# A change to a kernel

A Trainium2 kernel in raw Bass. Each change is traced through the code before it is run; then its result is given, and at the end why.

## The inputs

The reference program's inputs, by name, type and shape:

~~~text
L0_attn_hidden_states: float32 [8, 512, 128]
L0_attn_W_in: float32 [128, 256]
L0_attn_W_xproj: float32 [128, 40]
L0_attn_W_dt: float32 [8, 128]
L0_attn_b_dt: float32 [128]
L0_attn_A_log: float32 [128, 16]
L0_attn_D: float32 [128]
L0_attn_W_out: float32 [256, 128]
L0_attn_K_x: float32 [128, 1, 4]
L0_attn_b_x: float32 [128]
L0_attn_K_z: float32 [128, 1, 4]
L0_attn_b_z: float32 [128]
L0_ffn_router_w: float32 [16, 128]
L0_ffn_bias: float32 [16]
L0_ffn_gate_w: float32 [16, 128, 128]
L0_ffn_up_w: float32 [16, 128, 128]
L0_ffn_down_w: float32 [16, 128, 128]
L0_ffn_sh_gate_w: float32 [128, 256]
L0_ffn_sh_up_w: float32 [128, 256]
L0_ffn_sh_down_w: float32 [256, 128]
~~~

## The kernel

This version passes the check below. Parts that the changes do not touch are left out, as marked.

~~~python
import numpy as np
import concourse.bass as bass
from concourse import mybir
from contextlib import ExitStack
FP32 = mybir.dt.float32
F32R = mybir.dt.float32r
BF16 = mybir.dt.bfloat16
ALU = mybir.AluOpType
ACT = mybir.ActivationFunctionType
AX = mybir.AxisListType
P = 128
D = 128
BATCH, SEQ = 8, 512
TT = SEQ // P
E, NSH = 16, 2
NE = E + NSH
GROUPS, TOP_EXPERTS, TOP_GROUPS = 4, 4, 2
EPG = E // GROUPS
ROUTE_SCALE = 2.5
NS, RANK, TAPS = 16, 8, 4
EPS = 1e-5
LAG = 3
PARTS = 3
PAIRS = NS // 2
LOG1P = ((1.009357526868805, 1.1060679102671753), (-0.08225465651132796, 3.2574848537500833),
         (-1.4247416849819245, 2.7021171047885773), (-2.3216944609803276, 0.4324090385033215))
LOG1P_SCALE = 0.00523258431847857
LN_STEPS = 2 * TT + 1
def run(pieces):
    for _ in pieces:
        pass
class Steps:
    def __init__(self, eng, sem, base):
        self.eng, self.sem, self.base, self.n = eng, sem, base, 0
    def do(self, ins):
        ins.then_inc(self.sem, 1)
        self.n += 1
    def settle(self):
        self.eng.wait_ge(self.sem, self.base + self.n)
    def settle_apart(self):
        self.settle()
        self.eng.sem_inc(self.sem, 1)
        self.n += 1
def program(nc, x_in, w_in, w_xproj, w_dt, b_dt, a_log, d_skip, w_out, k_x, b_x, k_z, b_z,
            router_w, route_bias, gate_w, up_w, down_w, sh_gate_w, sh_up_w, sh_down_w, out):
    ctx = ExitStack()
    with ctx:
        def sb(name, shape, dt=FP32):
            return ctx.enter_context(nc.sbuf_tensor(name, shape, dt))
        def sem(name):
            return ctx.enter_context(nc.semaphore(name))
# ... lines 52 to 63 left out
        bank = [ctx.enter_context(nc.psum_tensor(f"bank{n}", [P, 2, SEQ], FP32)) for n in range(4)]
        router_sb = sb("router_sb", [P, E])
        bias_sb = sb("bias_sb", [P, TT, E])
        sel_e_row = sb("sel_e_row", [P, E], BF16)
        sel_n_row = sb("sel_n_row", [P, 2 * NS], BF16)
        sel_e = sb("sel_e", [P, E, P], BF16)
        before = sb("before", [P, GROUPS, GROUPS])
# ... lines 71 to 96 left out
        comb = sb("comb", [P, TT, E])
        rest = sb("rest", [P, TT, E])
        w_in_sb = sb("w_in_sb", [P, 2, P])
        taps_row = sb("taps_row", [P, 2, P, TAPS])
        w_tap = sb("w_tap", [P, 2, TAPS, P])
        w_xp = sb("w_xp", [P, RANK + 2 * NS])
        w_xp_t = sb("w_xp_t", [RANK, P])
        w_dt_sb = sb("w_dt_sb", [RANK, P])
# ... lines 105 to 109 left out
        d_sb = sb("d_sb", [P, 1])
        a_log_sb = sb("a_log_sb", [P, NS])
        a_neg = sb("a_neg", [P, NS])
        log_consts = sb("log_consts", [P, 2 * len(LOG1P)])
        sel_n = sb("sel_n", [P, 2 * NS, P], BF16)
        x_pad = sb("x_pad", [P, SEQ + TAPS - 1])
        u = [sb(f"u{n}", [P, SEQ]) for n in range(2)]
        z = [sb(f"z{n}", [P, SEQ]) for n in range(2)]
        delta = [sb(f"delta{n}", [P, SEQ]) for n in range(2)]
        du = [sb(f"du{n}", [P, SEQ]) for n in range(2)]
        bc_parts = [sb(f"bc_parts{n}", [P, SEQ], BF16) for n in range(2)]
        y_sb = sb("y_sb", [P, SEQ])
        setup = Setup(nc, ctx, dict(locals()))
# ... lines 123 to 125 left out
class Setup:
    CHUNKS = [(0, NSH), (NE - LAG, NE), (NSH, 6), (6, 10), (10, NE - LAG)]
    DVE_CHUNKS = 3
    SELECTS = 2 * (1 + PARTS)
    def __init__(self, nc, ctx, m):
        self.nc, self.m = nc, m
        def sem(name):
            return ctx.enter_context(nc.semaphore(name))
        self.x_first, self.x_rest = sem("x_first"), sem("x_rest")
        self.router_loaded, self.small_loaded = sem("router_loaded"), sem("small_loaded")
        self.experts_loaded = [sem(f"experts_loaded{n}") for n in range(len(self.CHUNKS))]
        self.idents, self.halves, self.selects = sem("idents"), sem("halves"), sem("selects")
        self.zeroed, self.consts = sem("zeroed"), sem("consts")
        self.selectors_done, self.edges, self.lo_pool = sem("selectors_done"), sem("edges"), sem("lo_pool")
        self.hi_done, self.lo_done, self.taps_done = sem("hi_done"), sem("lo_done"), sem("taps_done")
        self.xp_pe, self.xp_act, self.a_step = sem("xp_pe"), sem("xp_act"), sem("a_step")
# ... lines 142 to 170 left out
    def wait_small(self, eng):
        eng.wait_ge(self.small_loaded, self.small)
    def pool_first(self, pool):
        nc, m = self.nc, self.m
        for v in (m["ident"], m["ident_bf"]):
            nc.gpsimd.memset(v[:], 0.0).then_inc(self.idents, 1)
        nc.gpsimd.memset(m["before"][:], 1.0).then_inc(self.idents, 1)
        nc.gpsimd.memset(m["minus_half"][:], -0.5).then_inc(self.halves, 1)
        pool.wait_ge(self.idents, 3)
        for v in (m["ident"], m["ident_bf"]):
            nc.gpsimd.affine_select(out=v[:], in_=v[:], compare_op=ALU.not_equal, fill=1.0, base=0,
                                    pattern=[[-1, P]], channel_multiplier=1).then_inc(self.idents, 1)
        nc.gpsimd.affine_select(out=m["before"][:], in_=m["before"][:], compare_op=ALU.is_gt, fill=0.0, base=0,
                                pattern=[[1, GROUPS], [-1, GROUPS]], channel_multiplier=0).then_inc(self.idents, 1)
        pool.wait_ge(self.halves, 1)
    def pool_zeros(self, pool):
        nc, m = self.nc, self.m
        for v in (m["act_hi"][:].bitcast(FP32), m["act_lo"][:].bitcast(FP32)):
            nc.gpsimd.memset(v, 0.0).then_inc(self.zeroed, 1)
    def pool_second(self, pool):
        nc, m = self.nc, self.m
        steps = Steps(pool, self.selects, 0)
        for v in (m["sel_e_row"], m["sel_n_row"]):
            steps.do(nc.gpsimd.memset(v[:], 0.0))
        for part in range(PARTS):
            steps.settle()
            for v, rows in ((m["sel_e_row"], E), (m["sel_n_row"], 2 * NS)):
                steps.do(nc.gpsimd.affine_select(out=v[:], in_=v[:], compare_op=ALU.not_equal, fill=1.0,
                                                 base=-part * rows, pattern=[[-1, rows]], channel_multiplier=1))
        steps.settle()
        assert steps.n == self.SELECTS
        for v in (m["x_pad"][:, 0:1], m["x_pad"][:, SEQ + 1:SEQ + TAPS - 1], m["bc_parts"][0][:],
                  m["bc_parts"][1][:], m["u"][1][:], m["z"][1][:], m["y_sb"][:]):
            nc.gpsimd.memset(v, 0.0).then_inc(self.edges, 1)
        for n in range(self.DVE_CHUNKS, len(self.CHUNKS)):
            self.low_part(nc.gpsimd, pool, n, self.lo_pool)
        self.wait_small(pool)
        for h in range(2):
            for k in range(TAPS):
                nc.gpsimd.tensor_tensor(m["w_tap"][:, h, k, :], m["w_in_sb"][:, h, :], m["taps_row"][:, h, :, k],
                                        ALU.mult).then_inc(self.taps_done, 1)
    def act_high_parts(self, ae, chunks):
        for n in chunks:
            a, b = self.CHUNKS[n]
            ae.wait_ge(self.experts_loaded[n], 48)
            self.nc.scalar.activation(self.m["w_hi"][:, a:b], self.m["stage"][:, a:b], ACT.Copy
                                      ).then_inc(self.hi_done, 1)
    def act_selector(self, ae, name, rows):
        m = self.m
        ae.wait_ge(self.selects, self.SELECTS)
        self.nc.scalar.activation(m[name][:], m[f"{name}_row"][:].unsqueeze(2).broadcast_to([P, rows, P]),
                                  ACT.Copy).then_inc(self.selectors_done, 1)
    def low_part(self, engine, queue, n, done):
        a, b = self.CHUNKS[n]
        flat = lambda v: v[:, a:b].rearrange("p e n c -> p (e n c)")
        queue.wait_ge(self.hi_done, n + 1)
        engine.tensor_tensor(flat(self.m["w_lo"]), flat(self.m["stage"]),
                             flat(self.m["w_hi"]).bitcast(FP32), ALU.subtract).then_inc(done, 1)
    def dve_low_parts(self, dve, chunks):
        for n in chunks:
            self.low_part(self.nc.vector, dve, n, self.lo_done)
    def pe_wait_parts(self, pe, k):
        for n, (a, _) in enumerate(self.CHUNKS):
            if n == 1:
                a = 0
            if k == a and n < self.DVE_CHUNKS:
                pe.wait_ge(self.lo_done, n + 1)
            elif k == a:
                pe.wait_ge(self.lo_pool, n + 1 - self.DVE_CHUNKS)
    def dve_zeros(self, dve):
        nc, m = self.nc, self.m
        zero = Steps(dve, self.consts, 0)
        for v in (m["x_sb"][:, 0], m["x_sb"][:, BATCH + 1:], m["c_parts"][:]):
            zero.do(nc.vector.memset(v, 0.0))
        zero.do(nc.vector.memset(m["same_tile"][:], 1.0))
        for n, (a, b) in enumerate(LOG1P):
            if n == len(LOG1P) - 1:
                b *= LOG1P_SCALE
            zero.do(nc.vector.memset(m["log_consts"][:, 2 * n:2 * n + 1], a))
            zero.do(nc.vector.memset(m["log_consts"][:, 2 * n + 1:2 * n + 2], b))
# ... lines 251 to 253 left out
    def pe_delta_weight(self, pe, bank):
        nc, m = self.nc, self.m
        self.wait_small(pe)
        nc.tensor.transpose(bank[0:RANK, 0, 0:P], m["w_xp"][:, 0:RANK], m["ident"][:, :]).then_inc(self.xp_pe, 1)
        pe.wait_ge(self.xp_act, 1)
        nc.tensor.matmul(bank[:, 1, 0:P], m["w_xp_t"][:, :], m["w_dt_sb"][:, :], start=True,
                         stop=True).then_inc(self.xp_pe, 1)
    def act_delta_weight(self, ae, bank):
        nc, m = self.nc, self.m
        ae.wait_ge(self.xp_pe, 1)
        nc.scalar.activation(m["w_xp_t"][:, :], bank[0:RANK, 0, 0:P], ACT.Copy).then_inc(self.xp_act, 1)
        ae.wait_ge(self.xp_pe, 2)
        nc.scalar.activation(m["w_delta"][:, :], bank[:, 1, 0:P], ACT.Copy).then_inc(self.xp_act, 1)
    def act_decay_rates(self, ae):
        nc, m = self.nc, self.m
        nc.scalar.activation(m["a_neg"][:, :], m["a_log_sb"][:, :], ACT.Exp).then_inc(self.a_step, 1)
        ae.wait_ge(self.a_step, 1)
        nc.scalar.mul(m["a_neg"][:, :], m["a_neg"][:, :], -1.0).then_inc(self.a_step, 1)
        ae.wait_ge(self.a_step, 2)
def norm_stats(nc, steps, x_sb, slot, stats, mean_var, var_eps, ready):
    for t in range(TT):
        steps.do(nc.vector.bn_stats(stats[:, t, :], x_sb[:, slot, t, :]))
    yield
    steps.settle_apart()
    for t in range(TT):
        steps.do(nc.vector.bn_aggr(mean_var[:, t, :], stats[:, t, :]))
    steps.settle()
    nc.vector.tensor_scalar(var_eps[:, :], mean_var[:, :, 1], EPS, None, ALU.add).then_inc(ready, 1)
    yield
def norm_apply(nc, x_sb, slot, xn, mean_var, rstd, done):
    for t in range(TT):
        nc.vector.tensor_scalar(xn[:, t, :], x_sb[:, slot, t, :], mean_var[:, t, 0:1], rstd[:, t:t + 1],
                                ALU.subtract, ALU.mult).then_inc(done, 1)
def moe_phase(nc, ctx, tag, m, setup, out):
    (x_sb, ident, ident_bf, w_hi, w_lo, xn, stats, mean_var, var_eps, rstd, minus_half, bank, router_sb,
     bias_sb, sel_e, before, same_tile, xt, sg, act, act_hi, act_lo, out_t, c_t, c_parts, th,
     score, biased, pair_sum, g_score, g_ge, g_gt, g_rank, g_in, masked, top8, above, tied, n_above, tie_at,
     picked, total, comb, rest) = (m[n] for n in (
         "x_sb ident ident_bf w_hi w_lo xn stats mean_var var_eps rstd minus_half bank router_sb bias_sb "
         "sel_e before same_tile xt sg act act_hi act_lo out_t c_t c_parts th score biased "
         "pair_sum g_score g_ge g_gt g_rank g_in masked top8 above tied n_above tie_at picked total comb "
         "rest").split())
    h_bank, u_bank, c_bank = (bank[n] for n in range(3))
    acc, misc = bank[3][:, 0, :], bank[3][:, 1, :]
    misc_bf = misc.bitcast(BF16)
    def sem(name):
        return ctx.enter_context(nc.semaphore(f"{tag}_{name}"))
# ... lines 301 to 309 left out
    xt_ready, xt_copied, logits_ready, tanh_ready = (
        sem("xt_ready"), sem("xt_copied"), sem("logits_ready"), sem("tanh_ready"))
    parts_ready, ct_ready, ct_copied, x_split = (
        sem("parts_ready"), sem("ct_ready"), sem("ct_copied"), sem("x_split"))
    norm_step, route_step, stored = sem("norm_step"), sem("route_step"), sem("stored")
    ROUTE_STEPS = 34
    with (nc.sbuf_tensor(f"{tag}_x_hi", [P, 2, SEQ], F32R) as x_hi,
          nc.sbuf_tensor(f"{tag}_x_lo", [P, 2, SEQ], F32R) as x_lo, nc.Block() as block):
        @block.sync
        def _(sp):
            if setup:
                setup.load(sp)
            if out is not None:
                rows = out.rearrange("b (t p) d -> b p t d", p=P)
                with sp.Fori(0, BATCH) as i:
                    sp.wait_ge(x_added, i + 2)
                    sp.dma_start(rows[i], x_sb[:, i + 1]).then_inc(stored, 16)
                sp.wait_ge(stored, 16 * BATCH)
        @block.gpsimd
        def _(pool):
            def norm_root(r):
                pool.wait_ge(var_ready, r + 1)
                nc.gpsimd.tensor_tensor(rstd[:, :], var_eps[:, :], minus_half[:, :], ALU.pow).then_inc(rstd_ready, 1)
            if setup:
                setup.pool_first(pool)
                setup.pool_zeros(pool)
            norm_root(0)
            if setup:
                setup.pool_second(pool)
            with pool.Fori(0, BATCH // 2) as turn:
                for q in range(2):
                    i = turn * 2 + q
                    for k in range(NE):
                        if k == 3:
                            norm_root(i + 1)
                        g = i * NE + k
                        pool.wait_ge(hi_ready, g + 1)
                        nc.gpsimd.tensor_tensor(act_lo[:, k % 3], act[:, k % 2], act_hi[:, k % 3].bitcast(FP32),
                                                ALU.subtract).then_inc(lo_ready, 1)
        @block.scalar
        def _(ae):
            nc.scalar.preload_act_table_set("silu_and_others")
            def copy_xt(r):
                ae.wait_ge(xt_ready, r + 1)
                nc.scalar.activation(xt[:, :], misc, ACT.Copy).then_inc(xt_copied, 1)
            def tanh(r):
                ae.wait_ge(logits_ready, r + 1)
                nc.scalar.activation(th[:].rearrange("p t e -> p (t e)"), misc[:, 0:TT * E], ACT.Tanh,
                                     scale=0.5).then_inc(tanh_ready, 1)
            def read_acc(i):
                nc.scalar.activation(out_t[:, :], acc, ACT.Copy, scale=0.5).then_inc(acc_read, 1)
            copy_xt(0)
            if setup:
                setup.act_high_parts(ae, [0])
            tanh(0)
            if setup:
                setup.act_high_parts(ae, [1])
                setup.act_selector(ae, "sel_e", E)
                setup.act_high_parts(ae, [2, 3, 4])
                setup.act_selector(ae, "sel_n", 2 * NS)
            with ae.Fori(0, BATCH // 2) as turn:
                for q in range(2):
                    i = turn * 2 + q
                    for k in range(NE):
                        g = i * NE + k
                        if k == 1:
                            ae.wait_ge(ct_ready, i + 1)
                            nc.scalar.activation(c_t[:, :], misc_bf[:, 0:SEQ], ACT.Copy).then_inc(ct_copied, 1)
                        ae.wait_ge(h_ready, g + 1)
                        ae.wait_ge(act_ready, g + 1)
                        nc.scalar.activation(sg[:, k % 2], h_bank[:, k % 2], ACT.Silu).then_inc(sg_ready, 1)
                        for j in ([k - 1] if k else []) + ([k] if k == NE - 1 else []):
                            ae.wait_ge(act_ready, i * NE + j + 3)
                            ae.wait_ge(down_done, i * NE + j + LAG - 1)
                            nc.scalar.activation(act_hi[:, j % 3], act[:, j % 2], ACT.Copy).then_inc(hi_ready, 1)
                        if k == LAG - 1:
                            ae.wait_ge(down_done, i * NE + LAG + 1)
                            read_acc(i)
                        if k == 6:
                            ae.wait_ge(x_split, 2 * i + 2)
                            copy_xt(i + 1)
                        if k == 8:
                            tanh(i + 1)
            if setup:
                setup.act_delta_weight(ae, c_bank)
            ae.wait_ge(down_done, BATCH * NE + LAG + 1)
            ae.wait_ge(ot_ready, BATCH)
            read_acc(BATCH)
        @block.vector
        def _(dve):
            dve.sem_inc(sg_ready, 2)
            dve.sem_inc(w_done, 2)
            dve.sem_inc(act_ready, 2)
            dve.sem_inc(lo_ready, LAG)
            dve.sem_inc(down_done, 1)
            def stats_of(r, slot):
                steps = Steps(dve, norm_step, r * LN_STEPS)
                return norm_stats(nc, steps, x_sb, slot, stats, mean_var, var_eps, var_ready)
            def apply_to(r, slot):
                dve.wait_ge(rstd_ready, r + 1)
                norm_apply(nc, x_sb, slot, xn, mean_var, rstd, xn_ready)
            def route(r, first=False):
                s = Steps(dve, route_step, r * ROUTE_STEPS)
                flat = lambda a: a[:].rearrange("p t e -> p (t e)")
                grouped = lambda a: a[:].rearrange("p t (g e) -> p (t g) e", g=GROUPS)
                gs = g_score[:].rearrange("p t g -> p (t g)")
                dve.wait_ge(tanh_ready, r + 1)
                s.do(nc.vector.tensor_scalar(flat(score), flat(th), 0.5, 0.5, ALU.mult, ALU.add))
                s.settle()
                s.do(nc.vector.tensor_tensor(flat(biased), flat(score), flat(bias_sb), ALU.add))
                s.settle()
                yield
                b4, at = grouped(biased), 0
                for gap in range(1, EPG):
                    n = EPG - gap
                    s.do(nc.vector.tensor_tensor(pair_sum[:, :, at:at + n], b4[:, :, 0:n], b4[:, :, gap:EPG],
                                                 ALU.add))
                    at += n
                s.settle()
                s.do(nc.vector.tensor_reduce(gs, pair_sum[:], AX.X, ALU.max))
                s.settle()
                yield
                other = g_score[:].unsqueeze(2).broadcast_to([P, TT, GROUPS, GROUPS])
                own = g_score[:].unsqueeze(3).broadcast_to([P, TT, GROUPS, GROUPS])
# ... lines 434 to 436 left out
                s.do(nc.vector.tensor_tensor(g_ge[:], g_ge[:],
                                             before[:].unsqueeze(1).broadcast_to([P, TT, GROUPS, GROUPS]),
                                             ALU.mult))
                s.settle()
                s.do(nc.vector.tensor_tensor(g_ge[:], g_ge[:], g_gt[:], ALU.max))
                s.settle()
                s.do(nc.vector.tensor_reduce(g_rank[:], g_ge[:].rearrange("p t g h -> p (t g) h"), AX.X, ALU.add))
                s.settle()
                yield
                s.do(nc.vector.tensor_scalar(g_in[:], g_rank[:], float(TOP_GROUPS), None, ALU.is_lt))
                s.settle()
                g_in_e = g_in[:].unsqueeze(2).broadcast_to([P, TT * GROUPS, EPG])
                s.do(nc.vector.tensor_tensor(grouped(masked), grouped(biased), g_in_e, ALU.mult))
                s.settle()
                s.do(nc.vector.scalar_tensor_tensor(grouped(masked), g_in_e, -1.0, grouped(masked),
                                                    ALU.add, ALU.add))
                yield
                s.settle_apart()
                for t in range(TT):
                    s.do(nc.vector.max(top8[:, t, :], masked[:, t, :]))
                s.settle()
                yield
                fourth = top8[:, :, TOP_EXPERTS - 1:TOP_EXPERTS].broadcast_to([P, TT, E])
                s.do(nc.vector.tensor_tensor(above[:], masked[:], fourth, ALU.is_gt))
                s.do(nc.vector.tensor_tensor(tied[:], masked[:], fourth, ALU.is_equal))
                s.settle()
                s.do(nc.vector.tensor_reduce(n_above[:], above[:], AX.X, ALU.add))
                s.do(nc.vector.tensor_tensor_scan(flat(tie_at), flat(same_tile), flat(tied), 0.0,
                                                  ALU.mult, ALU.add))
                s.settle()
                s.do(nc.vector.tensor_tensor(tie_at[:], tie_at[:],
                                             n_above[:].unsqueeze(2).broadcast_to([P, TT, E]), ALU.add))
                s.settle()
                s.do(nc.vector.scalar_tensor_tensor(flat(picked), flat(tie_at), float(TOP_EXPERTS), flat(tied),
                                                    ALU.is_le, ALU.mult))
                s.settle()
                yield
                s.do(nc.vector.tensor_tensor(picked[:], picked[:], above[:], ALU.add))
                s.settle()
                s.do(nc.vector.tensor_tensor(picked[:], picked[:], score[:], ALU.mult))
                s.settle()
                s.do(nc.vector.tensor_reduce(total[:], picked[:], AX.X, ALU.add))
                s.settle()
                yield
                s.do(nc.vector.tensor_scalar(total[:], total[:], 1e-20, None, ALU.add))
                s.settle()
                s.do(nc.vector.reciprocal(total[:], total[:]))
                s.settle()
                s.do(nc.vector.scalar_tensor_tensor(comb[:], picked[:], ROUTE_SCALE,
                                                    total[:].unsqueeze(2).broadcast_to([P, TT, E]),
                                                    ALU.mult, ALU.mult))
                s.settle()
                yield
                if not first:
                    dve.wait_ge(ct_ready, r)
                s.do(nc.vector.tensor_copy(c_parts[:, :, 0:E], comb[:]))
                s.settle()
                s.do(nc.vector.tensor_tensor(rest[:], comb[:], c_parts[:, :, 0:E], ALU.subtract))
                s.settle()
                s.do(nc.vector.tensor_copy(c_parts[:, :, E:2 * E], rest[:]))
                s.settle()
                nc.vector.tensor_tensor(c_parts[:, :, 2 * E:3 * E], rest[:], c_parts[:, :, E:2 * E],
                                        ALU.subtract).then_inc(parts_ready, 1)
                assert s.n == ROUTE_STEPS, s.n
                yield
            def split_x(r, q):
                dve.wait_ge(xt_copied, r + 1)
                nc.vector.tensor_copy(x_hi[:, q], xt[:, :]).then_inc(x_split, 1)
                yield
                dve.wait_ge(x_split, 2 * r + 1)
                nc.vector.tensor_tensor(x_lo[:, q], xt[:, :], x_hi[:, q].bitcast(FP32),
                                        ALU.subtract).then_inc(x_split, 1)
                yield
            def add_rows(i):
                dve.wait_ge(ot_ready, i + 1)
                nc.vector.tensor_tensor(x_sb[:, i], x_sb[:, i], misc.rearrange("p (t d) -> p t d", t=TT),
                                        ALU.add).then_inc(x_added, 1)
            if setup:
                dve.wait_ge(setup.x_first, 16)
            run(stats_of(0, 1))
            apply_to(0, 1)
            if setup:
                setup.dve_zeros(dve)
                dve.wait_ge(setup.router_loaded, 32)
                dve.wait_ge(setup.idents, 6)
            run(split_x(0, 0))
            if setup:
                setup.dve_low_parts(dve, [0])
            run(route(0, first=True))
            if setup:
                setup.dve_low_parts(dve, range(1, setup.DVE_CHUNKS))
                dve.wait_ge(setup.x_rest, 16)
            with dve.Fori(0, BATCH // 2) as turn:
                for q in range(2):
                    i = turn * 2 + q
                    norming, routing, splitting = stats_of(i + 1, i + 2), route(i + 1), split_x(i + 1, 1 - q)
                    for k in range(NE):
                        g = i * NE + k
                        dve.wait_ge(sg_ready, g + 3)
                        if k >= NSH:
                            r = i * E + (k - NSH)
                            dve.wait_ge(cb_ready, r + 1)
                            nc.vector.tensor_tensor(sg[:, k % 2], sg[:, k % 2], c_bank[:, k % 2],
                                                    ALU.mult).then_inc(w_done, 1)
                        dve.wait_ge(u_ready, g + 1)
                        if k >= NSH:
                            dve.wait_ge(w_done, r + 3)
                        dve.wait_ge(lo_ready, g + LAG - 1)
                        nc.vector.tensor_tensor(act[:, k % 2], sg[:, k % 2], u_bank[:, k % 2],
                                                ALU.mult).then_inc(act_ready, 1)
                        if k in (1, 2):
                            next(norming)
                        if k == 4:
                            dve.wait_ge(xt_ready, i + 1)
# ... lines 551 to 553 left out
                        if k in (7, 8):
                            next(splitting)
                        if k == 9:
                            next(routing)
                        if 9 <= k <= 16:
                            next(routing)
            add_rows(BATCH)
            dve.wait_ge(x_added, BATCH + 1)
        @block.tensor
        def _(pe):
            def transpose_xn(r):
                pe.wait_ge(xn_ready, TT * (r + 1))
                for t in range(TT):
                    last = nc.tensor.transpose(misc[:, t * P:(t + 1) * P], xn[:, t, :], ident[:, :])
                last.then_inc(xt_ready, 1)
            def logits(r):
                pe.wait_ge(xt_copied, r + 1)
                for t in range(TT):
                    last = nc.tensor.matmul(misc[:, t * E:(t + 1) * E], xt[:, t * P:(t + 1) * P],
                                            router_sb[:, :], start=True, stop=True)
                last.then_inc(logits_ready, 1)
            def transpose_parts(r):
                pe.wait_ge(tanh_ready, r + 1)
                pe.wait_ge(parts_ready, r + 1)
                for t in range(TT):
                    last = nc.tensor.transpose(misc_bf[:, t * P:(t + 1) * P], c_parts[:, t, :], ident_bf[:, :])
                last.then_inc(ct_ready, 1)
            def down(i, k):
                j = k % NE
                pe.wait_ge(lo_ready, i * NE + k + 1 + LAG)
                if k == 0:
                    pe.wait_ge(acc_read, i + 1)
                dt = w_hi[:, j, 2, :], w_lo[:, j, 2, :]
                first, last = j == 0, j == NE - 1
                nc.tensor.matmul(acc, dt[0], act_hi[:, j % 3], start=first, stop=False, skip_group_check=True)
                nc.tensor.matmul(acc, dt[1], act_hi[:, j % 3], start=False, stop=False, skip_group_check=True)
                nc.tensor.matmul(acc, dt[0], act_lo[:, j % 3], start=False, stop=last,
                                 skip_group_check=True).then_inc(down_done, 1)
            def transpose_out(i):
                pe.wait_ge(acc_read, i + 1)
                for t in range(TT):
                    last = nc.tensor.transpose(misc[:, t * P:(t + 1) * P], out_t[:, t * P:(t + 1) * P], ident[:, :])
                last.then_inc(ot_ready, 1)
            def product(dst, n, k, q, new_row=None):
                if new_row is not None:
                    pe.wait_ge(x_split, 2 * new_row + 1)
                nc.tensor.matmul(dst, w_hi[:, k, n, :], x_hi[:, q], start=True, stop=False)
                nc.tensor.matmul(dst, w_lo[:, k, n, :], x_hi[:, q], start=False, stop=False)
                if new_row is not None:
                    pe.wait_ge(x_split, 2 * new_row + 2)
                return nc.tensor.matmul(dst, w_hi[:, k, n, :], x_lo[:, q], start=False, stop=True)
# ... lines 605 to 610 left out
            if setup:
                pe.wait_ge(setup.zeroed, 2)
                pe.wait_ge(setup.hi_done, 1)
                pe.wait_ge(setup.selectors_done, 1)
# ... lines 615 to 651 left out
            transpose_out(BATCH)
def mamba_phase(nc, ctx, m, setup):
    (x_sb, ident, xn, stats, mean_var, var_eps, rstd, minus_half, bank, w_tap, w_xp, w_delta, w_out_sb,
     b_x_sb, b_z_sb, b_dt_sb, d_sb, a_neg, log_consts, sel_n, x_pad, u, z, delta, du, bc_parts, y_sb, stage) = (
        m[n] for n in (
            "x_sb ident xn stats mean_var var_eps rstd minus_half bank w_tap w_xp w_delta w_out_sb b_x_sb "
            "b_z_sb b_dt_sb d_sb a_neg log_consts sel_n x_pad u z delta du bc_parts y_sb stage").split())
    b_bank, c_bank = bank[0], bank[1]
    y_acc, misc = bank[2][:, 0, :], bank[2][:, 1, :]
    front = bank[3]
    room = stage[:].rearrange("p a b c -> p (a b c)")
    at = [0]
    def place(*shape):
        n = int(np.prod(shape))
        at[0] += n
        v = room[:, at[0] - n:at[0]]
        return v.rearrange("p (a s l) -> p a s l", a=shape[0], s=shape[1]) if len(shape) == 3 else (
            v.rearrange("p (s l) -> p s l", s=shape[0]) if len(shape) == 2 else v)
    decay = place(2, 2, SEQ)
    state_in = place(2, SEQ), m["taps_row"][:].rearrange("p h c k -> p (h c k)").rearrange(
        "p (s l) -> p s l", s=2)
    state_c = place(2, 2, SEQ)
    soft_abs, soft_relu, soft_e = m["sg"][:, 0], m["sg"][:, 1], m["act"][:, 0]
    soft_factors = soft_abs, m["act"][:, 1], m["out_t"][:, :], place(SEQ)
    rest, second = m["xt"][:, :], m["c_t"][:, :]
    assert at[0] <= NE * 3 * P
    def sem(name):
        return ctx.enter_context(nc.semaphore(f"mb_{name}"))
    var_ready, rstd_ready, xn_ready, norm_step = (
        sem("var_ready"), sem("rstd_ready"), sem("xn_ready"), sem("norm_step"))
    xt_ready, xt_copied, conv_ready, gated = sem("xt_ready"), sem("xt_copied"), sem("conv_ready"), sem("gated")
    bc_ready, dt_ready = sem("bc_ready"), sem("dt_ready")
    first_part, rest_ready, second_part, parts_ready = (
        sem("first_part"), sem("rest_ready"), sem("second_part"), sem("parts_ready"))
    soft_act, soft_pool, du_ready = sem("soft_act"), sem("soft_pool"), sem("du_ready")
    b_ready, c_ready, decay_ready = sem("b_ready"), sem("c_ready"), sem("decay_ready")
    in_done = sem("in_done")
    scan_done = sem("scan_done")
    mul_done = sem("mul_done")
    sum_done = sem("sum_done")
    out_ready = sem("out_ready")
    x_added = sem("x_added")
    y_ready, zeroed = sem("y_ready"), sem("zeroed")
    pair_added = sem("pair_added")
    ACT_SOFT, POOL_SOFT = 11, 5
    SOFT_PIECES = (0, 0, 0, 1, 2, 2, 1, 0)
    with nc.sbuf_tensor("states", [P, 2, 2, SEQ], FP32) as states, nc.Block() as block:
        @block.gpsimd
        def _(pool):
            def norm_root(r):
                pool.wait_ge(var_ready, r + 1)
                nc.gpsimd.tensor_tensor(rstd[:, :], var_eps[:, :], minus_half[:, :], ALU.pow).then_inc(rstd_ready, 1)
            def soft(r, q):
                count = Steps(pool, soft_pool, r * POOL_SOFT)
                pool.wait_ge(soft_act, (r + 1) * ACT_SOFT)
                product = soft_e
                for factor in soft_factors:
                    count.settle()
                    count.do(nc.gpsimd.tensor_tensor(soft_e, product, factor, ALU.mult))
                    yield
                count.settle()
                count.do(nc.gpsimd.tensor_tensor(delta[q][:, :], soft_e, soft_relu, ALU.add))
                assert count.n == POOL_SOFT
                yield
                count.settle()
                nc.gpsimd.tensor_tensor(du[q][:, :], delta[q][:, :], u[q][:, :], ALU.mult).then_inc(du_ready, 1)
                yield
            norm_root(0)
            norm_root(1)
            run(soft(0, 0))
            with pool.Fori(0, BATCH // 2) as turn:
                for q in range(2):
                    i = turn * 2 + q
                    softening = soft(i + 1, 1 - q)
                    for n in range(PAIRS):
                        pool.wait_ge(mul_done, i * PAIRS + n + 3)
                        both = state_c[:, n % 2]
                        nc.gpsimd.tensor_tensor(both[:, 0], both[:, 0], both[:, 1], ALU.add).then_inc(pair_added, 1)
                        if n == 3:
                            norm_root(i + 2)
                        for _ in range(SOFT_PIECES[n]):
                            next(softening)
        @block.scalar
        def _(ae):
            def copy_xt(r):
                ae.wait_ge(xt_ready, r + 1)
                nc.scalar.activation(x_pad[:, 1:SEQ + 1], misc, ACT.Copy).then_inc(xt_copied, 1)
            def gelu(r, h, dst, bias):
                ae.wait_ge(conv_ready, 2 * r + 1 + h)
                nc.scalar.activation(dst[:, :], front[:, h, :], ACT.Gelu, bias=bias[:, 0:1]).then_inc(gated, 1)
                nc.scalar.preload_act_table_set("exp_and_others")
            def parts(r, q):
                ae.wait_ge(bc_ready, r + 1)
                nc.scalar.activation(bc_parts[q][0:2 * NS, :], front[0:2 * NS, 0, :], ACT.Copy).then_inc(first_part, 1)
                yield
                ae.wait_ge(rest_ready, r + 1)
                nc.scalar.activation(second[0:2 * NS, :], rest[0:2 * NS, :], ACT.Copy).then_inc(second_part, 1)
                yield
                nc.scalar.activation(bc_parts[q][2 * NS:4 * NS, :], rest[0:2 * NS, :], ACT.Copy).then_inc(parts_ready, 1)
                yield
            def soft(r):
                s = Steps(ae, soft_act, r * ACT_SOFT)
                ae.wait_ge(dt_ready, r + 1)
                s.do(nc.scalar.activation(soft_abs, front[:, 1, :], ACT.Abs, bias=b_dt_sb[:, 0:1]))
                s.do(nc.scalar.activation(soft_relu, front[:, 1, :], ACT.Relu, bias=b_dt_sb[:, 0:1]))
                s.settle()
                s.do(nc.scalar.activation(soft_e, soft_abs, ACT.Exp, scale=-1.0))
                s.settle()
                yield
                for n, factor in enumerate(soft_factors):
                    s.do(nc.scalar.activation(factor, soft_e, ACT.Square, bias=log_consts[:, 2 * n:2 * n + 1]))
                s.settle()
                yield
                for n, factor in enumerate(soft_factors):
                    scale = LOG1P_SCALE if n == len(soft_factors) - 1 else 1.0
                    s.do(nc.scalar.activation(factor, factor, ACT.Identity, scale=scale,
                                              bias=log_consts[:, 2 * n + 1:2 * n + 2]))
                assert s.n == ACT_SOFT
                yield
            def decays(i, n, q):
                ae.wait_ge(scan_done, i * PAIRS + n + 1)
                if n == 0:
                    ae.wait_ge(soft_pool, (i + 1) * POOL_SOFT)
                for s in range(2):
                    nc.scalar.activation(decay[:, n % 2, s, 1:SEQ], delta[q][:, 1:SEQ], ACT.Exp,
                                         scale=a_neg[:, 2 * n + s:2 * n + s + 1]).then_inc(decay_ready, 1)
            setup.act_decay_rates(ae)
            copy_xt(0)
            gelu(0, 0, u[0], b_x_sb)
            run(soft(0))
            run(parts(0, 0))
            gelu(0, 1, z[0], b_z_sb)
            copy_xt(1)
            ae.wait_ge(zeroed, 3)
            decays(0, 0, 0)
            with ae.Fori(0, BATCH // 2) as turn:
                for q in range(2):
                    i = turn * 2 + q
                    for n in range(PAIRS):
                        if n < PAIRS - 1:
                            decays(i, n + 1, q)
                        else:
                            decays(i + 1, 0, 1 - q)
                        if n == 1:
                            ae.wait_ge(y_ready, i + 1)
                            gelu(i + 1, 0, u[1 - q], b_x_sb)
                        if n == 2:
                            ae.wait_ge(soft_pool, (i + 1) * POOL_SOFT)
                            softening, splitting = soft(i + 1), parts(i + 1, 1 - q)
                        if n in (2, 3):
                            next(softening)
                        if n == 3:
                            next(softening)
                        if n in (3, 4, 5):
                            next(splitting)
                        if n == 7:
                            ae.wait_ge(out_ready, i + 2)
                            gelu(i + 1, 1, z[1 - q], b_z_sb)
                            copy_xt(i + 2)
        @block.vector
        def _(dve):
            def stats_of(r, slot):
                steps = Steps(dve, norm_step, r * LN_STEPS)
                return norm_stats(nc, steps, x_sb, slot, stats, mean_var, var_eps, var_ready)
            def apply_to(r, slot):
                dve.wait_ge(rstd_ready, r + 1)
                norm_apply(nc, x_sb, slot, xn, mean_var, rstd, xn_ready)
            def parts(r, q):
                dve.wait_ge(first_part, r + 1)
                nc.vector.tensor_tensor(rest[0:2 * NS, :], front[0:2 * NS, 0, :], bc_parts[q][0:2 * NS, :],
                                        ALU.subtract).then_inc(rest_ready, 1)
                yield
                dve.wait_ge(second_part, r + 1)
                nc.vector.tensor_tensor(bc_parts[q][4 * NS:6 * NS, :], rest[0:2 * NS, :], second[0:2 * NS, :],
                                        ALU.subtract).then_inc(parts_ready, 1)
                yield
            dve.sem_inc(scan_done, 2)
            dve.sem_inc(mul_done, 2)
            for credited in (sum_done, pair_added, out_ready, x_added):
                dve.sem_inc(credited, 1)
            for v in (decay[:, 0, :, 0:1], decay[:, 1, :, 0:1], state_c[:, 1, 0]):
                nc.vector.memset(v, 0.0).then_inc(zeroed, 1)
            run(stats_of(0, 1))
            apply_to(0, 1)
            run(stats_of(1, 2))
            dve.wait_ge(xt_ready, 1)
            apply_to(1, 2)
            run(parts(0, 0))
            def input_of(g, n, q):
                dve.wait_ge(b_ready, g + 1)
                dve.wait_ge(scan_done, g + 1)
                nc.vector.tensor_tensor(state_in[n % 2], du[q][:, :].unsqueeze(1).broadcast_to([P, 2, SEQ]),
                                        b_bank[:], ALU.mult).then_inc(in_done, 1)
            def finish_y(i, q):
                dve.wait_ge(sum_done, i * PAIRS + 2)
                dve.wait_ge(out_ready, i + 1)
                nc.vector.scalar_tensor_tensor(y_sb[:, :], u[q][:, :], d_sb[:, 0:1], y_acc,
                                               ALU.mult, ALU.add).then_inc(y_ready, 1)
            dve.wait_ge(du_ready, 1)
            input_of(0, 0, 0)
            with dve.Fori(0, BATCH // 2) as turn:
                for q in range(2):
                    i = turn * 2 + q
                    splitting = parts(i + 1, 1 - q)
                    for n in range(PAIRS):
                        g = i * PAIRS + n
                        dve.wait_ge(decay_ready, 2 * g + 2)
                        dve.wait_ge(in_done, g + 1)
                        dve.wait_ge(mul_done, g + 1)
                        nc.vector.tensor_tensor_scan(
                            states[:, n % 2].rearrange("p s l -> p (s l)"),
                            decay[:, n % 2].rearrange("p s l -> p (s l)"),
                            state_in[n % 2].rearrange("p s l -> p (s l)"), 0.0, ALU.mult, ALU.add
                        ).then_inc(scan_done, 1)
                        if n == 1:
                            finish_y(i, 1 - q)
                        if n == PAIRS - 1:
                            dve.wait_ge(du_ready, i + 2)
                        input_of(g + 1, n + 1, q if n < PAIRS - 1 else 1 - q)
                        dve.wait_ge(c_ready, g + 1)
                        dve.wait_ge(scan_done, g + 3)
                        dve.wait_ge(sum_done, g + 1)
                        nc.vector.tensor_tensor(state_c[:, n % 2], states[:, n % 2], c_bank[:],
                                                ALU.mult).then_inc(mul_done, 1)
                        if n == 2:
                            run(stats_of(i + 2, i + 3))
                        if n in (4, 5):
                            next(splitting)
                        if n == 5:
                            dve.wait_ge(out_ready, i + 2)
                            nc.vector.tensor_tensor(x_sb[:, i], x_sb[:, i],
                                                    misc.rearrange("p (t d) -> p t d", t=TT),
                                                    ALU.add).then_inc(x_added, 1)
                        if n == 6:
                            dve.wait_ge(xt_ready, i + 2)
                            apply_to(i + 2, i + 3)
            finish_y(BATCH, 1)
            dve.wait_ge(out_ready, BATCH + 2)
            nc.vector.tensor_tensor(x_sb[:, BATCH], x_sb[:, BATCH], misc.rearrange("p (t d) -> p t d", t=TT),
                                    ALU.add).then_inc(x_added, 1)
            dve.wait_ge(x_added, BATCH + 2)
        @block.tensor
        def _(pe):
            def transpose_xn(r):
                pe.wait_ge(x_added, r)
                pe.wait_ge(xn_ready, TT * (r + 1))
                for t in range(TT):
                    last = nc.tensor.transpose(misc[:, t * P:(t + 1) * P], xn[:, t, :], ident[:, :])
                last.then_inc(xt_ready, 1)
            def conv(r, h, taps):
                pe.wait_ge(xt_copied, r + 1)
                for k in taps:
                    last = nc.tensor.matmul(front[:, h, :], w_tap[:, h, k, :], x_pad[:, k:k + SEQ],
                                            start=(k == 0), stop=(k == TAPS - 1))
                if TAPS - 1 in taps:
                    last.then_inc(conv_ready, 1)
            def project_bc(r, q):
                pe.wait_ge(gated, 2 * r + 1)
                nc.tensor.matmul(front[0:2 * NS, 0, :], w_xp[:, RANK:], u[q][:, :], start=True,
                                 stop=True).then_inc(bc_ready, 1)
            def project_delta(r, q):
                nc.tensor.matmul(front[:, 1, :], w_delta[:, :], u[q][:, :], start=True,
                                 stop=True).then_inc(dt_ready, 1)
            def spread(dst, i, n, q, c):
                for s in range(2):
                    last = nc.tensor.matmul(dst[:, s, :], sel_n[:, c * NS + 2 * n + s, :], bc_parts[q][:, :],
                                            start=True, stop=True)
                return last
            def add_states(g, n):
                pe.wait_ge(pair_added, g + 2)
                nc.tensor.matmul(y_acc, ident[:, :], state_c[:, n % 2, 0, :], start=(n == 0),
                                 stop=(n == PAIRS - 1), skip_group_check=True).then_inc(sum_done, 1)
            def project_out(i, q, tiles):
                pe.wait_ge(y_ready, i + 1)
                for t in tiles:
                    cols = slice(t * P, (t + 1) * P)
                    nc.tensor.matmul(misc[:, cols], y_sb[:, cols], w_out_sb[:, 0, :], start=True, stop=False)
                    last = nc.tensor.matmul(misc[:, cols], z[1 - q][:, cols], w_out_sb[:, 1, :], start=False,
                                            stop=True)
                if TT - 1 in tiles:
                    last.then_inc(out_ready, 1)
# ... lines 933 to 937 left out
            project_delta(0, 0)
            pe.wait_ge(soft_act, 2)
            conv(0, 1, range(TAPS))
            transpose_xn(1)
            pe.wait_ge(parts_ready, 2)
            spread(b_bank, 0, 0, 0, 0).then_inc(b_ready, 1)
            pe.wait_ge(zeroed, 3)
            nc.tensor.matmul(y_acc, ident[:, :], state_c[:, 1, 0, :], start=True, stop=False, skip_group_check=True)
            with pe.Fori(0, BATCH // 2) as turn:
                for q in range(2):
                    i = turn * 2 + q
                    first = {1: lambda: conv(i + 1, 0, [2]),
                             2: lambda: project_bc(i + 1, 1 - q), 3: lambda: project_out(i, q, [0, 1]),
                             5: lambda: conv(i + 1, 1, [0]), 6: lambda: conv(i + 1, 1, [2]),
                             7: lambda: transpose_xn(i + 2)}
                    second = {0: lambda: conv(i + 1, 0, [0, 1]), 1: lambda: conv(i + 1, 0, [3]),
                              2: lambda: project_delta(i + 1, 1 - q), 4: lambda: project_out(i, q, [2, 3]),
                              5: lambda: conv(i + 1, 1, [1]), 6: lambda: conv(i + 1, 1, [3])}
                    for n in range(PAIRS):
# ... lines 957 to 960 left out
                        else:
                            pe.wait_ge(parts_ready, 2 * (i + 2))
                            spread(b_bank, i, 0, 1 - q, 0).then_inc(b_ready, 1)
                        if n == 3:
                            pe.wait_ge(xt_copied, i + 2)
                        if n == 5:
                            pe.wait_ge(soft_act, (i + 1) * ACT_SOFT + 2)
                        if n in first:
                            first[n]()
                        pe.wait_ge(mul_done, g + 2)
                        spread(c_bank, i, n, q, 1).then_inc(c_ready, 1)
                        if n in second:
                            second[n]()
                        if n == 1:
                            pe.wait_ge(y_ready, i + 1)
# ... lines 976 to 979 left out
_INS = ["L0_attn_hidden_states", "L0_attn_W_in", "L0_attn_W_xproj", "L0_attn_W_dt", "L0_attn_b_dt",
# ... lines 981 to 983 left out
_COLUMNS = {"L0_attn_b_dt", "L0_attn_D", "L0_attn_b_x", "L0_attn_b_z"}
def kernel(**inputs):
# ... lines 986 to 989 left out
    for name in _INS:
# ... lines 991 to 999 left out
        args.append(nc.dram_tensor(f"in_{name}", a.shape, mybir.dt.from_np(a.dtype), kind="ExternalInput").ap())
    args.append(nc.dram_tensor("out_0", (BATCH, SEQ, D), FP32, kind="ExternalOutput").ap())
# ... lines 1002 to 1005 left out
~~~

## The check

Each version is built for the chip and then run in the instruction-level simulator with its race detector on. The run must end, and the outputs must be finite and agree with the reference within bounds. A version can fail by a data race, a semaphore race, a deadlock, NaN or inf, wrong values, a read of memory that it has not written, or a refusal by the build. The simulator fills memory that was never written with NaN and refuses most reads of bytes that still belong to an earlier tile.

## Change 1, to the kernel above

~~~diff
--- before.py
+++ after.py
@@ -694,6 +694,7 @@
     y_ready, zeroed = sem("y_ready"), sem("zeroed")
     pair_added = sem("pair_added")
     ACT_SOFT, POOL_SOFT = 11, 5
+    SQUARES = 7
     SOFT_PIECES = (0, 0, 0, 1, 2, 2, 1, 0)
     with nc.sbuf_tensor("states", [P, 2, 2, SEQ], FP32) as states, nc.Block() as block:
         @block.gpsimd
@@ -716,9 +717,13 @@
                 count.settle()
                 nc.gpsimd.tensor_tensor(du[q][:, :], delta[q][:, :], u[q][:, :], ALU.mult).then_inc(du_ready, 1)
                 yield
+            def third_part(r, q):
+                pool.wait_ge(second_part, r + 1)
+                nc.gpsimd.tensor_tensor(bc_parts[q][4 * NS:6 * NS, :], rest[0:2 * NS, :], second[0:2 * NS, :],
+                                        ALU.subtract).then_inc(parts_ready, 1)
             norm_root(0)
             norm_root(1)
-            run(soft(0, 0))
+            third_part(0, 0)
             with pool.Fori(0, BATCH // 2) as turn:
                 for q in range(2):
                     i = turn * 2 + q
@@ -731,6 +736,8 @@
                             norm_root(i + 2)
                         for _ in range(SOFT_PIECES[n]):
                             next(softening)
+                        if n == 6:
+                            third_part(i + 1, 1 - q)
         @block.scalar
         def _(ae):
             def copy_xt(r):
@@ -778,12 +785,15 @@
             setup.act_decay_rates(ae)
             copy_xt(0)
             gelu(0, 0, u[0], b_x_sb)
-            run(soft(0))
+            softening = soft(0)
+            next(softening)
+            next(softening)
+            ae.sem_inc(soft_act, ACT_SOFT - SQUARES)
             run(parts(0, 0))
+            ae.wait_ge(zeroed, 3)
+            decays(0, 0, 0)
             gelu(0, 1, z[0], b_z_sb)
             copy_xt(1)
-            ae.wait_ge(zeroed, 3)
-            decays(0, 0, 0)
             with ae.Fori(0, BATCH // 2) as turn:
                 for q in range(2):
                     i = turn * 2 + q
@@ -816,15 +826,22 @@
             def apply_to(r, slot):
                 dve.wait_ge(rstd_ready, r + 1)
                 norm_apply(nc, x_sb, slot, xn, mean_var, rstd, xn_ready)
-            def parts(r, q):
+            def rest_of_parts(r, q):
                 dve.wait_ge(first_part, r + 1)
                 nc.vector.tensor_tensor(rest[0:2 * NS, :], front[0:2 * NS, 0, :], bc_parts[q][0:2 * NS, :],
                                         ALU.subtract).then_inc(rest_ready, 1)
-                yield
-                dve.wait_ge(second_part, r + 1)
-                nc.vector.tensor_tensor(bc_parts[q][4 * NS:6 * NS, :], rest[0:2 * NS, :], second[0:2 * NS, :],
-                                        ALU.subtract).then_inc(parts_ready, 1)
-                yield
+            def first_soft():
+                count = Steps(dve, soft_pool, 0)
+                dve.wait_ge(soft_act, SQUARES)
+                for (_, b), square in zip(LOG1P, soft_factors):
+                    count.settle()
+                    count.do(nc.vector.scalar_tensor_tensor(soft_e, square, b, soft_e, ALU.add, ALU.mult))
+                count.settle()
+                count.do(nc.vector.scalar_tensor_tensor(delta[0][:, :], soft_e, LOG1P_SCALE, soft_relu,
+                                                        ALU.mult, ALU.add))
+                assert count.n == POOL_SOFT
+                count.settle()
+                nc.vector.tensor_tensor(du[0][:, :], delta[0][:, :], u[0][:, :], ALU.mult).then_inc(du_ready, 1)
             dve.sem_inc(scan_done, 2)
             dve.sem_inc(mul_done, 2)
             for credited in (sum_done, pair_added, out_ready, x_added):
@@ -836,7 +853,8 @@
             run(stats_of(1, 2))
             dve.wait_ge(xt_ready, 1)
             apply_to(1, 2)
-            run(parts(0, 0))
+            rest_of_parts(0, 0)
+            first_soft()
             def input_of(g, n, q):
                 dve.wait_ge(b_ready, g + 1)
                 dve.wait_ge(scan_done, g + 1)
@@ -852,7 +870,6 @@
             with dve.Fori(0, BATCH // 2) as turn:
                 for q in range(2):
                     i = turn * 2 + q
-                    splitting = parts(i + 1, 1 - q)
                     for n in range(PAIRS):
                         g = i * PAIRS + n
                         dve.wait_ge(decay_ready, 2 * g + 2)
@@ -875,8 +892,8 @@
                                                 ALU.mult).then_inc(mul_done, 1)
                         if n == 2:
                             run(stats_of(i + 2, i + 3))
-                        if n in (4, 5):
-                            next(splitting)
+                        if n == 4:
+                            rest_of_parts(i + 1, 1 - q)
                         if n == 5:
                             dve.wait_ge(out_ready, i + 2)
                             nc.vector.tensor_tensor(x_sb[:, i], x_sb[:, i],
~~~

### Trace

1. The hunks, in order.
- Hunk 1: constant `SQUARES = 7`.
- Hunk 2: pool gains `third_part` (writes `bc_parts[q][64:96]` from `rest`, `second`; waits `second_part`, increments `parts_ready`); `run(soft(0, 0))` leaves the pool and `third_part(0, 0)` takes its place.
- Hunk 3: pool loop calls `third_part(i + 1, 1 - q)` at n == 6.
- Hunk 4: ScalarE runs two of three pieces of `soft(0)`, then `ae.sem_inc(soft_act, 4)`; `decays(0, 0, 0)` moves ahead of `gelu(0, 1, ...)` and `copy_xt(1)`.
- Hunk 5: DVE `parts` shrinks to `rest_of_parts`; new `first_soft` writes `soft_e`, `delta[0]`, `du[0]`; touches `soft_act`, `soft_pool`, `du_ready`.
- Hunks 6 to 8: the DVE calls follow: `rest_of_parts(0, 0)`, `first_soft()`, and `rest_of_parts(i + 1, 1 - q)` at n == 4.

2. Counting `soft_act` in row 0. First `next`: Abs, Relu (2), settle, Exp (3), settle. Second `next`: four Squares (7), then `s.settle()` waits for 7 before the yield. So `sem_inc(soft_act, 4)` issues only after all seven completions and lifts the value 7 to 11 = `ACT_SOFT`. Row 1 starts from base 11. The counts agree with the constants.

3. Can different increments meet a `soft_act` wait? `dve.wait_ge(soft_act, SQUARES)` needs 7. The jump of 4 stands behind ScalarE's own wait for 7, so the value cannot reach 7 before the fourth Square completes. `pe.wait_ge(soft_act, 2)` is met by Abs and Relu only, since Exp is behind a settle at 2. No wait in the new code names a value between 8 and 11: the pool's first wait is now `(1 + 1) * 11 = 22`, the PE's loop wait is 13, 24, and so on. The jump passes over no waited value. How the detector treats an increment running beside another engine's pending wait, the Trainium skill does not say; by the arithmetic the wait at 7 has one meeting increment.

4. Arithmetic of `first_soft`. Old: e times (sq0+b0)(sq1+b1)(sq2+b2)(S·sq3+S·b3), plus relu. New: four times `soft_e = (square + b) * soft_e` with the unscaled `b` from `LOG1P`, then `soft_e * LOG1P_SCALE + soft_relu`. The same product; only the rounding order differs in fp32. `square` n is `(e + a_n)^2` from the unchanged Square. All operands are fp32 SBUF starting at partition 0, scalars are immediates.

5. Hazards inside `first_soft`. It overwrites `soft_e` (`act[:, 0]`), which the Squares read: closed by the wait at 7. `soft_factors[0]` is `soft_abs`, rewritten by Square 0, read after 7. Each DVE step is preceded by `count.settle()`: waits 0, 1, 2, 3, 4, then 5 before `du[0]`. `soft_pool` ends at 5. `u[0]` is written by `gelu(0, 0)`; Abs waits `dt_ready` 1, which follows `project_bc`'s `gated` wait on the PE; `rest_of_parts(0, 0)` also waited `first_part` 1, behind `bc_ready` 1, behind `gated` 1. The read of `u[0]` is ordered.

6. `soft_pool` now has two writers. Pool `soft(1, 1)` has base 5. Its first instruction is behind `soft_act >= 22` and `count.settle()` at 5. ScalarE reaches `soft(1)` only after `ae.wait_ge(soft_pool, 5)`, so all five DVE increments precede any pool increment. That same wait orders ScalarE's rewrite of `soft_abs`, `soft_relu`, `soft_e` and the factors after the DVE reads. `du_ready` 1 comes from DVE and is waited by `dve.wait_ge(du_ready, 1)`; the pool's increment for 2 needs `soft_act` 22, which needs `decays(0, 2)` waiting `scan_done >= 3`, a scan behind that DVE wait. Each value has a single source.

7. Prologue deadlock? ScalarE: soft pieces (need `dt_ready` 1), `parts(0, 0)`: waits `bc_ready` 1, then `rest_ready` 1. DVE reaches `rest_of_parts` after `apply_to(1, 2)`, needing `rstd_ready` 2 (pool `norm_root(1)`, before `third_part`) and `xt_ready` 1. Then `first_soft` finds 7 already reached. ScalarE's `decays(0, 0, 0)` waits `scan_done` 1 (credited 2), `soft_pool` 5. PE: `conv(0, 1)`, `transpose_xn(1)`, `parts_ready` 2 (ScalarE's third piece and pool `third_part(0, 0)` behind `second_part` 1). No instruction here waits on `gelu(0, 1)` or `copy_xt(1)`. Lines 933 to 937 are left out. The chain completes.

8. Moving `gelu(0, 1)` and `copy_xt(1)` later. `decays` touches `decay`, `delta[0]`, `a_neg`; none is shared with those two. `decay[:, 0, s, 1:]` is written behind the wait for `zeroed` 3, moved along with it. Readers of `x_pad` wait `xt_copied`; `front[:, 1]` is next written by `project_delta(1)`, after `project_bc(1)` waits `gated` 3, which includes `gelu(0, 1)`. Closed.

9. `third_part` operands. Output `bc_parts[q][64:96]` bf16, inputs `rest` (`xt`) and `second` (`c_t`) on partitions 0 to 31, all SBUF, so the rule that GpSimd cannot reach PSUM is respected. Both inputs start at the same partition. The output starts 64 partitions away. The Trainium skill, "GPSIMD Engine Reference", says core k works on its own 16 partitions for ordinary compute, which raises the question of a builder refusal for this shift; the page states no refusal rule, and the printed lines cannot settle it. The dtype of `c_t` is in lines left out. This stays an open risk.

10. Ordering of `third_part`. Reads: `second_part >= r + 1` follows ScalarE's copy, which waited `rest_ready >= r + 1`, so `rest` is ordered too. Next writes: `rest_of_parts(r + 1)` waits `first_part` r + 2, behind `bc_ready` r + 2; `project_bc(r + 1)` is issued by the PE after `pe.wait_ge(parts_ready, 2 * (r + 1))` (r = 0: 2 in the prologue; r = 1: 4 at i = 0, n = 7; r = 8: 18). `second` is rewritten behind `rest_ready` r + 2, the same chain. Write to `bc_parts[1 - q][64:96]` at i: last read by the spreads of row i − 1, which precede `project_bc(i + 1)` on the PE; the Trainium skill, "TensorE: Matmul & The Clock Gate", states matmuls complete in program order, so `bc_ready` covers them. Rows 96 to 127 keep the zeros of `pool_second`.

11. `parts_ready` waits are at even values, two increments per row, and row r + 1's increments depend on `bc_ready` r + 2, after the PE's wait. Totals: 9 rows, 18, last wait 2·(7 + 2) = 18.

12. Loop deadlock at i = 0. Pool n = 6: `mul_done >= 9` (DVE g = 6), one soft piece, then `second_part >= 2`. ScalarE issues that at n = 4, behind `rest_ready` 2 from DVE n = 4, behind `first_part` 2 from ScalarE n = 3. The PE waits `parts_ready` 4 at n = 7; `mul_done` 9 needs `c_ready` 7, from PE n = 6. `du_ready` 2 is the pool's sixth piece at n = 6, before `third_part`. DVE n = 7 waits `du_ready` 2 and `b_ready` 9, both reachable. `pair_added` for n = 6 precedes `third_part`. i = 3 and i = 7 shift by `PAIRS` with waits 5 and 9 on `second_part`; no cycle forms.

13. Weighing. No race, miscount or cycle follows from the printed lines. The riskiest new access is the pool's read of `rest` and `second` against their rewrite for the next row, closed by `pe.wait_ge(parts_ready, 2 * (i + 2))` ahead of `project_bc`. Remaining risks, in order: a refusal of the partition-shifted GpSimd output, then a complaint about `ae.sem_inc(soft_act, 4)`. The forecast is a pass.

Verdict before the run: it passes the check (chance of passing: 66 in 100).

### Result

The version failed with a data race.

~~~text
RaceCondition: Serialization hazard (Pool instruction with Q7 core 4 writing SBUF partitions 64-79 then Pool instruction with Q7 core 0 writing SBUF partitions 64-79): the earlier instruction is Pool instruction #209 and engine Pool is only synchronized with Pool instructions through #207 when the current instruction issues; two Q7 cores both reading, or both writing, the same 16 SBUF partitions at the same time can corrupt data and hang the Pool engine (seen on trn2 hardware). Make the Pool engine wait for the earlier instruction's completion before it issues the current one.
Earlier instruction:
I-2470 :  PL TensorTensor wait:S[mb_soft_pool]>=R[Pool_tmp_2467] out=[dt.float32@du1_set:[[512, 128], [1, 512]]] in=[dt.float32@delta1_set:[[512, 128], [1, 512]], dt.float32@u1_set:[[512, 128], [1, 512]]] op=AluOpType.mult  update:S[mb_du_ready]++1
Current instruction:
I-2472 :  PL TensorTensor wait:S[mb_second_part]>=R[Pool_tmp_2428] out=[dt.bfloat16@bc_parts1_set+32768:[[512, 32], [1, 512]]] in=[dt.float32@xt_set:[[512, 32], [1, 512]], dt.bfloat16@c_t_set:[[512, 32], [1, 512]]] op=AluOpType.subtract  update:S[mb_parts_ready]++1
~~~

## Trying a fix

The message names two Pool instructions. #209 is the `du[q]` multiply on `du1`, which increments `mb_du_ready`; core 4 writes partitions 64-79. The current one is `third_part`, with output `bc_parts[q][4 * NS:6 * NS, :]`; cores count from its start partition, so core 0 writes 64-79. At n == 6 the sixth soft piece issues the multiply and `third_part(i + 1, 1 - q)` follows, waiting only on `second_part`. Pool is synchronized through #207. The added call at n == 6 set this off. A repair can supply Pool's wait for the multiply: `du_ready` is 1 from `first_soft` plus i + 1 Pool increments, so i + 2. Placed in the loop, it spares `third_part(0, 0)`, where `rstd_ready`, `rest_ready` and `second_part` already order `norm_root(1)`.

~~~diff
--- before.py
+++ after.py
@@ -738,4 +738,5 @@
                             next(softening)
                         if n == 6:
+                            pool.wait_ge(du_ready, i + 2)
                             third_part(i + 1, 1 - q)
         @block.scalar
~~~

The wait needs only the multiply issued just before it, so it adds no cycle; counts run from 2 to 9. Since its completion also covers the earlier pair addition, all cores are free. After `third_part`, the n == 7 addition waits `mul_done`, behind `c_ready` and likely the PE's `parts_ready` wait, so the reverse core overlap is closed too. The remaining risk is a later fault that this stop hid. Chance of passing: 88 in 100.

The patched version passed the check.

The run confirms that the wait `du_ready >= i + 2` closes the reported overlap with no deadlock; a chip was not run. The patch cures the fault and keeps the subtraction on GpSimd. It gives up the overlap of the `du[q]` product with `third_part` across the Q7 cores. The forecast's "likely" for n == 7 is a guess: the `parts_ready` wait is printed, but the condition above its `else` is left out.

## Why change 1 failed

The deciding rule comes from the message: two Q7 cores must not both write, or both read, the same 16 partitions at once. Here the two writes were to different tensors. The Trainium skill, "GPSIMD Engine Reference", says that consecutive Pool instructions are no barrier between cores, and gives stale reads as the consequence.

In the passing kernel the subtraction ran on VectorE, and the `du[q]` product's Pool neighbours were unshifted. The message says that such an overlap can corrupt data and hang the Pool engine on trn2.

The trace in hindsight. Step 9 saw that "The output starts 64 partitions away" but asked only about "a builder refusal"; the build accepted it. Its premise that each core is tied to fixed partitions is false: the cores are counted from each operand's start partition. Step 10 then ordered `third_part` tensor by tensor and never looked at its Pool neighbours, although the page cited in step 9 warns that consecutive Pool instructions do not order the cores.

Step 12 had the pair: "`du_ready` 2 is the pool's sixth piece at n = 6, before `third_part`". It used that only against deadlock.

Step 13's "No race" is false. It also named the pool's read of `rest` and `second` as the riskiest new access, where the write to partitions 64 to 95 was the one at fault. Its second risk, `ae.sem_inc(soft_act, ACT_SOFT - SQUARES)`, stands in the patched version, which passes. That settles the question of step 3 here: an increment ordered after the increments that a `wait_ge` counted is safe, and this one follows ScalarE's own wait for 7. The semaphore counts recount correctly.

To carry over. For each operand of an instruction moved to GpSimd, count the Q7 cores from that operand's start partition, and do the same for the Pool instructions that may still run beside it. Where one core's writes fall on 16 partitions that a different core writes in another Pool instruction, or one core's reads on 16 partitions that a different core reads, a wait chain or an explicit drain must cover the completion of the earlier instruction before the later one issues, even when the tensors differ.
